# A change to a kernel

A Trainium2 kernel in raw Bass. Each change is traced through the code before it is run; then its result is given, and at the end why.

## The inputs

From the reference program:

~~~python
kernel_name = 'mk_decoder_preln_d2_seqx_r8_2c9508'
~~~

The reference program's inputs, by name, type and shape:

~~~text
x: float32 [32, 128, 128]
ctx_1024: float32 [32, 128, 128]
L0_attn_qkv_w: float32 [384, 128]
L0_attn_qkv_b: float32 [384]
L0_attn_out_w: float32 [128, 128]
L0_attn_out_b: float32 [128]
L0_attn_decay_alpha: float32 [16]
L0_xattn_Wq1: float32 [16, 128, 8]
L0_xattn_bq1: float32 [16, 8]
L0_xattn_Wk1: float32 [16, 128, 8]
L0_xattn_bk1: float32 [16, 8]
L0_xattn_Wv1: float32 [16, 128, 8]
L0_xattn_bv1: float32 [16, 8]
L0_xattn_Wo1: float32 [128, 128]
L0_xattn_bo1: float32 [128]
L0_xattn_Wq2: float32 [16, 128, 8]
L0_xattn_bq2: float32 [16, 8]
L0_xattn_Wk2: float32 [16, 128, 8]
L0_xattn_bk2: float32 [16, 8]
L0_xattn_Wv2: float32 [16, 128, 8]
L0_xattn_bv2: float32 [16, 8]
L0_xattn_Wo2: float32 [128, 128]
L0_xattn_bo2: float32 [128]
L0_ffn_gate_w: float32 [8, 128]
L0_ffn_gate_b: float32 [8]
L0_ffn_w1: float32 [8, 128, 512]
L0_ffn_b1: float32 [8, 512]
L0_ffn_w2: float32 [8, 512, 128]
L0_ffn_b2: float32 [8, 128]
L1_attn_Wq: float32 [8, 8]
L1_attn_Wk: float32 [8, 8]
L1_attn_Wv: float32 [8, 8]
L1_attn_W_out: float32 [128, 128]
L1_attn_b_out: float32 [128]
L1_ffn_Wg: float32 [128, 8]
L1_ffn_bg: float32 [8]
L1_ffn_W1: float32 [8, 128, 512]
L1_ffn_b1: float32 [8, 512]
L1_ffn_W2: float32 [8, 512, 128]
L1_ffn_b2: float32 [8, 128]
~~~

## The kernel

This version passes the check below. Parts that the changes do not touch are left out, as marked.

~~~python
from contextlib import ExitStack, contextmanager
import numpy as np
import concourse.bass as bass
from concourse import mybir
ALU = mybir.AluOpType
ACT = mybir.ActivationFunctionType
AX = mybir.AxisListType
F32 = mybir.dt.float32
BF16 = mybir.dt.bfloat16
U32 = mybir.dt.uint32
P = 128
NSEQ = 32
H = 16
HD = 8
GS = 2
NG = NSEQ // GS
GT = GS * P
RING = 4
HB = 4
NB = H // HB
EPS = 1e-5
DECAY = 0.9
NE = 8
FF = 512
FC = FF // P
CAP = 640
TB = 8
BT = NSEQ * P // TB
Q_PART = (0, 0, 0, 1, 1, 2)
K_PART = (0, 1, 2, 0, 1, 0)
PAIRS = len(Q_PART)
ROWS_QK = PAIRS * HD
ROWS_ALL = ROWS_QK + 2
def wait(eng, sem, count, most=None, unit=1):
    if isinstance(count, int):
        if most is not None:
            count = min(count, most)
        if count <= 0:
            return
    eng.wait_ge(sem, count * unit)
def settle(eng, passed):
    eng.sem_inc(passed, 1)
@contextmanager
def semaphores(nc):
    taken = []
    def take(name):
        taken.append(nc.alloc_semaphore(name))
        return taken[-1]
    yield take
    nc.clear_and_free_semaphores(taken)
    nc.all_engine_barrier()
def attention_stage(nc, name, X, w, scale, extra, q_from_h, kv_dram, h_out, hT, const, x_dram=None):
    with semaphores(nc) as take, ExitStack() as ctx:
        def sb(n, shape, dt=F32):
            return ctx.enter_context(nc.sbuf_tensor(f"{name}_{n}", shape, dt))
        def psum(n, shape):
            return ctx.enter_context(nc.psum_tensor(f"{name}_{n}", shape, F32))
        def sem(n):
            return take(f"{name}_{n}")
        own_kv = kv_dram is None
        ps_s = psum("ps_s", [P, 2, 512])
        ps_t = psum("ps_t", [P, 2, 512])
        ps_o = psum("ps_o", [P, NB, P])
        ps_x = psum("ps_x", [P, 512])
        ps_q = psum("ps_q", [P, 512])
        ps_e = psum("ps_e", [P, 512])
        wq, wk, wv, wo = (sb(k, [P, P]) for k in ("wq", "wk", "wv", "wo"))
        bq, bk = sb("bq", [P, 1]), sb("bk", [P, 1])
        bqs = sb("bqs", [P, 1])
# ... lines 70 to 74 left out
        vareps = sb("vareps", [P, GS])
        rstd = sb("rstd", [P, GS])
        xnT = sb("xnT", [P, GT])
        qf, kf = sb("qf", [P, GT]), sb("kf", [P, GT])
        rest = sb("rest", [P, GT])
        qp, kp = sb("qp", [P, 3, GT], BF16), sb("kp", [P, 3, GT], BF16)
        qst = sb("qst", [ROWS_ALL, RING, H, GT], BF16)
        kst = sb("kst", [ROWS_ALL, RING, H, GT], BF16)
        v1 = sb("v1", [P, RING, GS, H, 32])
        mx = sb("mx", [P, 2, H])
        mp = sb("mp", [H, 2, 2, P], BF16)
        pt = sb("pt", [P, NB, HB * P])
        osb = sb("osb", [P, GS, NB * P])
        rden = sb("rden", [P, H])
        on = sb("on", [P, GS, P])
        oT = sb("oT", [P, GT])
        passed_pool, passed_dve, passed_sync = sem("passed_pool"), sem("passed_dve"), sem("passed_sync")
        w_in = sem("w_in")
        bias_ready = sem("bias_ready")
        set_up = sem("set_up")
        in_dma = [sem(f"in_dma{k}") for k in range(6 if x_dram is not None else 2)]
        stats_a, stats_ready, var_ready, rstd_ready = sem("stats_a"), sem("stats_ready"), sem("var_ready"), sem("rstd_ready")
        xn_ready, xtr_done, xT_ready = sem("xn_ready"), sem("xtr_done"), sem("xT_ready")
        q_done, k_done, v_done = sem("q_done"), sem("k_done"), sem("v_done")
        qf_ready, kf_ready, v_ready = sem("qf_ready"), sem("kf_ready"), sem("v_ready")
        part, q_split, k_split = sem("part"), sem("q_split"), sem("k_split")
        stack_dma = [sem(f"stack_dma{k}") for k in range(RING)]
        s_ready, s_max = sem("s_ready"), sem("s_max")
        mtr_done, m_hi, m_split = sem("mtr_done"), sem("m_hi"), sem("m_split")
        m_dma = [sem(f"m_dma{k}") for k in range(2)]
        t_ready, p_ready, pv_done = sem("t_ready"), sem("p_ready"), sem("pv_done")
        o_copied, otr_done, den_ready, o_normed = sem("o_copied"), sem("otr_done"), sem("den_ready"), sem("o_normed")
        ontr_done, oT_ready, oproj_done, biased, x_done = sem("ontr_done"), sem("oT_ready"), sem("oproj_done"), sem("biased"), sem("x_done")
        N_W = 4 + (2 if w["bq"] is not None else 0) + (1 if w["bv"] is not None else 0) + 1
        def schedule(eng, body, engines_loop):
            for i in range(-4, 1):
                body(eng, i, i % RING, i // RING)
            with engines_loop(0, 3) as lap:
                for t in range(1, 1 + RING):
                    body(eng, lap * RING + t, t % RING, lap + t // RING)
            for i in range(1 + 3 * RING, NG + 1):
                body(eng, i, i % RING, i // RING)
        def wrap(g):
            return g if isinstance(g, int) else g % NG
        def seq_on(n):
            return not isinstance(n, int) or 0 <= n < NSEQ
        def group_on(g):
            return not isinstance(g, int) or 0 <= g < NG
        block = ctx.enter_context(nc.Block())
        @block.sync
        def _(sync):
            for tile, key in ((wq, "wq"), (wk, "wk"), (wv, "wv"), (wo, "wo")):
                sync.dma_start(tile[:, :], w[key]).then_inc(w_in, 16)
            if w["bq"] is not None:
                sync.dma_start(bq[:, :], w["bq"]).then_inc(w_in, 16)
                sync.dma_start(bk[:, :], w["bk"]).then_inc(w_in, 16)
            if w["bv"] is not None:
                sync.dma_start(bv[:, :], w["bv"].partition_broadcast(P)).then_inc(w_in, 16)
            if h_out:
                sync.dma_start(bo_col[:, :], w["bo"].rearrange("(a b) -> a b", b=1)).then_inc(w_in, 16)
            else:
                sync.dma_start(bo[:, :], w["bo"].partition_broadcast(P)).then_inc(w_in, 16)
            if x_dram is not None:
                for g in range(NG):
                    sync.dma_start(X[:, GS * g:GS * (g + 1), :],
                                   x_dram[GS * g:GS * (g + 1)].rearrange("s t d -> t s d")).then_inc(in_dma[min(g, 5)], 16)
            sync.wait_ge(set_up, 2)
            def body(sync, i, r, lap):
                p1, p2 = i + 4, i + 3
                if not own_kv and group_on(p1):
                    wait(sync, xtr_done, p1 - 1)
                    settle(sync, passed_sync)
                    sync.dma_start(xn[:, r % 2, :, :], kv_dram[bass.ds(wrap(p1) * GS, GS)].rearrange("s t d -> t s d")).then_inc(in_dma[r % 2], 16)
                if seq_on(2 * i + 2):
                    max_rows(sync, 2 * i + 2, 0, (r + 1) % RING)
                if group_on(p2):
                    slot = (r + 3) % RING
                    wait(sync, t_ready, (p2 - RING + 1) * GS * NB)
                    settle(sync, passed_sync)
                    wait(sync, q_split, p2 + 1)
                    for k in range(PAIRS):
                        sync.dma_start(qst[HD * k:HD * (k + 1), slot, :, :], qp[:, Q_PART[k], :]).then_inc(stack_dma[slot], 16)
                if seq_on(2 * i + 3):
                    max_rows(sync, 2 * i + 3, 1, (r + 1) % RING)
                if group_on(p2):
                    wait(sync, k_split, p2 + 1)
                    for k in range(PAIRS):
                        sync.dma_start(kst[HD * k:HD * (k + 1), slot, :, :], kp[:, K_PART[k], :]).then_inc(stack_dma[slot], 16)
            def max_rows(sync, m, s, slot):
                wait(sync, m_split, m + 1)
                settle(sync, passed_sync)
                for k in range(2):
                    sync.dma_start(qst[ROWS_QK + k:ROWS_QK + k + 1, slot, :, s * P:(s + 1) * P],
                                   mp[:, s, k, :]).then_inc(m_dma[s], 16)
            schedule(sync, body, sync.Fori)
        @block.gpsimd
        def _(pool):
            nc.gpsimd.memset(v1[:, :, :, :, :], 0.0).then_inc(part, 1)
            pool.wait_ge(part, 1)
            nc.gpsimd.memset(v1[:, :, :, :, HD:HD + 1], 1.0).then_inc(set_up, 1)
            pool.wait_ge(set_up, 1)
            nc.gpsimd.memset(kst[32:ROWS_ALL, :, :, :], 1.0).then_inc(set_up, 1)
            def split(pool, src, dst, ready, done, g, n0):
                wait(pool, ready, g + 1)
                settle(pool, passed_pool)
                nc.gpsimd.tensor_copy(dst[:, 0, :], src[:, :]).then_inc(part, 1)
                wait(pool, part, n0 + 1)
                nc.gpsimd.tensor_tensor(rest[:, :], src[:, :], dst[:, 0, :], ALU.subtract).then_inc(part, 1)
                wait(pool, part, n0 + 2)
                settle(pool, passed_pool)
                nc.gpsimd.tensor_copy(dst[:, 1, :], rest[:, :]).then_inc(part, 1)
                wait(pool, part, n0 + 3)
                nc.gpsimd.tensor_tensor(dst[:, 2, :], rest[:, :], dst[:, 1, :], ALU.subtract).then_inc(done, 1)
            def body(pool, i, r, lap):
                p1, p2 = i + 4, i + 3
                if group_on(p2):
                    prev = (r + 2) % RING
                    wait(pool, stack_dma[prev], lap + (r + 2) // RING + 1, unit=16 * 2 * PAIRS)
                    wait(pool, k_split, p2)
                    split(pool, qf, qp, qf_ready, q_split, p2, 1 + 6 * p2)
                    wait(pool, q_split, p2 + 1)
                    split(pool, kf, kp, kf_ready, k_split, p2, 1 + 6 * p2 + 3)
                if own_kv and group_on(p1):
                    wait(pool, stats_ready, p1 + 1)
                    settle(pool, passed_pool)
                    nc.gpsimd.tensor_scalar(vareps[:, :], stat[:, :, 1], EPS, None, ALU.add).then_inc(var_ready, 1)
                    wait(pool, var_ready, p1 + 1)
                    nc.gpsimd.tensor_tensor(rstd[:, :], vareps[:, :], const["minus_half"][:, 0:GS], ALU.pow).then_inc(rstd_ready, 1)
            schedule(pool, body, pool.Fori)
        @block.vector
        def _(dve):
            dve.wait_ge(w_in, 16 * N_W)
            if w["bq"] is not None:
                dve.tensor_scalar(bqs[:, :], bq[:, :], scale, None, ALU.mult).then_inc(bias_ready, 1)
            dve.wait_ge(set_up, 2)
            def smax(dve, m, s, c):
                wait(dve, s_ready, m * NB + c + 1)
                if c == 0:
                    wait(dve, mtr_done, m - 1)
                dve.tensor_reduce(mx[:, s, HB * c:HB * (c + 1)], ps_s[:, c % 2, :].rearrange("q (h k) -> q h k", h=HB),
                                  AX.X, ALU.max).then_inc(s_max, 1)
            def msplit(dve, m, s, uses):
                wait(dve, mtr_done, m + 1)
                wait(dve, m_dma[s], uses, unit=32)
                dve.tensor_scalar(mp[:, s, 0, :], ps_q[0:H, 0:P], -1.0, None, ALU.mult).then_inc(m_hi, 1)
                wait(dve, m_hi, m + 1)
                dve.scalar_tensor_tensor(out=mp[:, s, 1, :], in0=ps_q[0:H, 0:P], scalar=-1.0, in1=mp[:, s, 0, :],
                                         op0=ALU.mult, op1=ALU.subtract).then_inc(m_split, 1)
            def normalise(dve, n, s):
                wait(dve, otr_done, n + 1)
                heads = ps_e[:, :].rearrange("q (h e) -> q h e", e=32)
                dve.reciprocal(rden[:, :], heads[:, :, HD:HD + 1].rearrange("q h e -> q (h e)")).then_inc(den_ready, 1)
                wait(dve, den_ready, n + 1)
                dve.tensor_tensor(on[:, s, :].rearrange("q (h e) -> q h e", e=HD), heads[:, :, 0:HD],
                                  rden[:, :].unsqueeze(2).to_broadcast([P, H, HD]), ALU.mult).then_inc(o_normed, 1)
            def body(dve, i, r, lap):
                p1, p2 = i + 4, i + 3
                for s in range(GS):
                    m = 2 * i + 3 + s
                    for c in range(NB):
                        if seq_on(m):
                            smax(dve, m, (1 + s) % 2, c)
                        at = (s, c)
                        if at == (0, 0) and seq_on(2 * i - 2):
                            normalise(dve, 2 * i - 2, 0)
                        if at == (0, 1) and seq_on(2 * i + 2):
                            msplit(dve, 2 * i + 2, 0, i + 1)
                        if at == (0, 2) and own_kv and group_on(p1):
                            if x_dram is not None:
                                if isinstance(p1, int) and p1 < 5:
                                    dve.wait_ge(in_dma[p1], 16)
                                if isinstance(p1, int) and p1 == 4:
                                    dve.wait_ge(in_dma[5], 16 * (NG - 5))
                            wait(dve, xn_ready, GS * p1)
                            for j in range(GS):
                                dve.bn_stats(stat6[:, j, :], X[:, bass.ds(wrap(p1) * GS + j, 1), :].rearrange("t s d -> t (s d)")).then_inc(stats_a, 1)
                            for j in range(GS):
                                wait(dve, stats_a, GS * p1 + j + 1)
                                settle(dve, passed_dve)
                                op = dve.bn_aggr(stat[:, j, :], stat6[:, j, :])
                            op.then_inc(stats_ready, 1)
                        if at == (0, 3) and seq_on(2 * i - 1):
                            normalise(dve, 2 * i - 1, 1)
                        if at == (1, 0) and own_kv and group_on(p1):
                            wait(dve, rstd_ready, p1 + 1)
                            wait(dve, xtr_done, p1 - 1)
                            for j in range(GS):
                                dve.tensor_scalar(xn[:, r % 2, j, :], X[:, bass.ds(wrap(p1) * GS + j, 1), :].rearrange("t s d -> t (s d)"),
                                                  stat[:, j, 0:1], rstd[:, j:j + 1], ALU.subtract, ALU.mult).then_inc(xn_ready, 1)
                        if at == (1, 1) and seq_on(2 * i + 3):
                            msplit(dve, 2 * i + 3, 1, i + 1)
                        if at == (1, 1) and group_on(p2):
                            wait(dve, v_done, p2 + 1)
                            wait(dve, pv_done, (p2 - RING + 1) * GS * NB)
                            out = v1[:, (r + 3) % RING, :, :, 0:HD]
                            vals = ps_x[:, 0:GT].rearrange("t (s h e) -> t s h e", s=GS, e=HD)
                            if w["bv"] is not None:
                                for j in range(GS):
                                    op = dve.tensor_tensor(out[:, j], vals[:, j], bv[:, :].rearrange("t (h e) -> t h e", e=HD), ALU.add)
                            else:
                                op = dve.tensor_copy(out, vals)
                            op.then_inc(v_ready, 1)
                        if at == (1, 2) and group_on(i - 1) and not h_out:
                            g = i - 1
                            wait(dve, oproj_done, g + 1)
                            res = ps_e[:, 0:GT].rearrange("t (s d) -> t s d", s=GS)
                            dve.tensor_tensor(res, res, bo[:, :].unsqueeze(1).to_broadcast([P, GS, P]), ALU.add).then_inc(biased, 1)
                            wait(dve, biased, g + 1)
                            xg = X[:, bass.ds(g * GS, GS), :]
                            dve.tensor_tensor(xg, xg, res, ALU.add).then_inc(x_done, 1)
            schedule(dve, body, dve.Fori)
        @block.scalar
        def _(act):
            act.wait_ge(w_in, 16 * N_W)
            if w["bq"] is not None:
                act.wait_ge(bias_ready, 1)
            def exp_bank(act, n, c):
                wait(act, t_ready, n * NB + c + 1)
                wait(act, pv_done, (n - 1) * NB + c + 1)
                nc.scalar.activation(pt[:, c, :], ps_t[:, c % 2, :], ACT.Exp).then_inc(p_ready, 1)
            def copy_o(act, n, s):
                wait(act, pv_done, (n + 1) * NB)
                wait(act, otr_done, n - 1)
                nc.scalar.activation(osb[:, s, :], ps_o[:, :, :].rearrange("p b q -> p (b q)"), ACT.Identity).then_inc(o_copied, 1)
            def body(act, i, r, lap):
                p1, p2 = i + 4, i + 3
                for s in range(GS):
                    n = 2 * i + s
                    for c in range(NB):
                        if seq_on(n):
                            exp_bank(act, n, c)
                        at = (s, c)
                        if at == (0, 0) and seq_on(2 * i - 1):
                            copy_o(act, 2 * i - 1, 1)
                        if at == (0, 1) and group_on(p2):
                            wait(act, q_done, p2 + 1)
                            wait(act, q_split, p2)
                            nc.scalar.activation(qf[:, :], ps_q[:, 0:GT], ACT.Identity, scale=scale,
                                                 **({"bias": bqs[:, :]} if w["bq"] is not None else {})).then_inc(qf_ready, 1)
                        if at == (0, 3) and group_on(p2):
                            wait(act, k_done, p2 + 1)
                            wait(act, k_split, p2)
                            nc.scalar.activation(kf[:, :], ps_q[:, 0:GT], ACT.Identity,
                                                 **({"bias": bk[:, :]} if w["bq"] is not None else {})).then_inc(kf_ready, 1)
                        if at == (1, 0) and seq_on(2 * i):
                            copy_o(act, 2 * i, 0)
                        if at == (1, 1) and group_on(i - 1):
                            wait(act, ontr_done, i)
                            wait(act, oproj_done, i - 1)
                            nc.scalar.activation(oT[:, :], ps_e[:, 0:GT], ACT.Identity).then_inc(oT_ready, 1)
                        if at == (1, 2) and group_on(i - 1) and h_out:
                            wait(act, oproj_done, i)
                            nc.scalar.activation(hT[:, bass.ds((i - 1) * GT, GT)], ps_e[:, 0:GT], ACT.Identity,
                                                 bias=bo_col[:, :]).then_inc(x_done, 1)
                        if at == (1, 3) and group_on(p1):
                            wait(act, xtr_done, p1 + 1)
                            wait(act, v_done, p1)
                            nc.scalar.activation(xnT[:, :], ps_x[:, 0:GT], ACT.Identity).then_inc(xT_ready, 1)
            schedule(act, body, act.Fori)
        @block.tensor
        def _(pe):
            pe.wait_ge(w_in, 16 * N_W)
            def scores(pe, m, s, c, slot, uses):
                wait(pe, s_max, m * NB + c - 1)
                if c == 0:
                    wait(pe, stack_dma[slot], uses, unit=16 * 2 * PAIRS)
                if extra == "alibi":
                    pe.matmul(ps_s[:, c % 2, :], const["dist"][:, :], const["slope"][:, 0, HB * c:HB * (c + 1), :],
                              start=True, stop=False, skip_group_check=True)
                if extra == "causal":
                    pe.matmul(ps_s[:, c % 2, :], const["ident16"][:, :], const["mask_qk"][:, :, :],
                              start=True, stop=False, skip_group_check=True)
                for j in range(HB):
                    h = HB * c + j
                    op = pe.matmul(ps_s[:, c % 2, j * P:(j + 1) * P], qst[0:ROWS_QK, slot, h, s * P:(s + 1) * P],
                                   kst[0:ROWS_QK, slot, h, s * P:(s + 1) * P], start=extra is None, stop=True, skip_group_check=extra is not None)
                op.then_inc(s_ready, 1)
            def scores_t(pe, n, s, c, slot, i):
                wait(pe, p_ready, n * NB + c - 1)
                if c == 0:
                    wait(pe, m_dma[s], i + 1, unit=32)
                if extra == "alibi":
                    for k in range(3):
                        pe.matmul(ps_t[:, c % 2, :], const["dist"][:, :], const["slope"][:, k, HB * c:HB * (c + 1), :],
                                  start=k == 0, stop=False, skip_group_check=True)
                if extra == "causal":
                    pe.matmul(ps_t[:, c % 2, :], const["ident16"][:, :], const["mask_kq"][:, :, :],
                              start=True, stop=False, skip_group_check=True)
                for j in range(HB):
                    h = HB * c + j
                    op = pe.matmul(ps_t[:, c % 2, j * P:(j + 1) * P], kst[0:ROWS_ALL, slot, h, s * P:(s + 1) * P],
                                   qst[0:ROWS_ALL, slot, h, s * P:(s + 1) * P], start=extra is None, stop=True, skip_group_check=extra is not None)
                op.then_inc(t_ready, 1)
            def weigh(pe, n, s, c, slot, g):
                wait(pe, p_ready, n * NB + c + 1)
                if c == 0:
                    wait(pe, o_copied, n)
                    wait(pe, v_ready, g + 1)
                for j in range(HB):
                    op = pe.matmul(ps_o[32 * j:32 * (j + 1), c, :], v1[:, slot, s, HB * c + j, :],
                                   pt[:, c, j * P:(j + 1) * P], start=True, stop=True, tile_position=(0, 32 * j))
                op.then_inc(pv_done, 1)
            def body(pe, i, r, lap):
                p1, p2 = i + 4, i + 3
                for s in range(GS):
                    m, n = 2 * i + 3 + s, 2 * i + s
                    m_slot = (r + 1 + s) % RING
                    for c in range(NB):
# ... lines 383 to 391 left out
                        if at == (0, 0) and group_on(p2):
                            wait(pe, xT_ready, p2 + 1)
                            wait(pe, m_split, 2 * i + 2, NSEQ)
                            wait(pe, kf_ready, p2)
                            src = hT[:, bass.ds(p2 * GT, GT)] if q_from_h else xnT[:, :]
                            pe.matmul(ps_q[:, 0:GT], wq[:, :], src, start=True, stop=True).then_inc(q_done, 1)
                        if at == (0, 1) and seq_on(2 * i + 2):
                            transpose_max(pe, 2 * i + 2, 0, i)
                        if at == (0, 2) and group_on(p2):
                            wait(pe, m_split, 2 * i + 3, NSEQ)
                            wait(pe, qf_ready, p2 + 1)
                            pe.matmul(ps_q[:, 0:GT], wk[:, :], xnT[:, :], start=True, stop=True).then_inc(k_done, 1)
                        if at == (0, 2) and seq_on(2 * i - 1):
                            transpose_out(pe, 2 * i - 1, 1)
# ... lines 406 to 425 left out
                        if at == (1, 2) and group_on(p1):
                            if own_kv:
                                wait(pe, xn_ready, GS * (p1 + 1))
                            else:
                                wait(pe, in_dma[r % 2], 2 * lap + r // 2 + 3, unit=16)
                            wait(pe, v_ready, p1)
                            for j in range(GS):
                                op = pe.transpose(ps_x[:, j * P:(j + 1) * P], xn[:, r % 2, j, :], const["ident"][:, :])
                            op.then_inc(xtr_done, 1)
                        if at == (1, 3) and seq_on(2 * i):
                            wait(pe, x_done, i)
                            transpose_out(pe, 2 * i, 0)
            def transpose_max(pe, m, s, i):
                wait(pe, s_max, (m + 1) * NB)
                wait(pe, m_split, m)
                wait(pe, qf_ready if s == 0 else kf_ready, i + 4, NG)
                pe.transpose(ps_q[0:H, 0:P], mx[:, s, :], const["ident"][:, :]).then_inc(mtr_done, 1)
            def transpose_out(pe, n, s):
                wait(pe, o_copied, n + 1)
                wait(pe, o_normed, n)
                for b in range(NB):
                    op = pe.transpose(ps_e[:, b * P:(b + 1) * P], osb[:, s, b * P:(b + 1) * P], const["ident"][:, :])
                op.then_inc(otr_done, 1)
            schedule(pe, body, pe.Fori)
def setup_stage(nc, const, c, alpha):
    with semaphores(nc) as take, ExitStack() as ctx:
        def sb(n, shape, dt=F32):
            return ctx.enter_context(nc.sbuf_tensor(f"set_{n}", shape, dt))
        def sem(n):
            return take(f"set_{n}")
        dist, mask_qk, mask_kq = sb("dist", [P, P]), sb("mqk", [P, P]), sb("mkq", [P, P])
# ... lines 457 to 459 left out
        part, rest = sb("part", [P, 3, H], BF16), sb("rest", [P, 2, H])
# ... lines 461 to 463 left out
        def _(sync):
            sync.dma_start(const["ident"][:, :], c["ident"]).then_inc(landed, 16)
            sync.dma_start(dist[:, :], c["dist"]).then_inc(landed, 16)
            sync.dma_start(mask_qk[:, :], c["mask"]).then_inc(landed, 16)
            sync.dma_start(mask_kq[:, :], c["mask_t"]).then_inc(landed, 16)
            sync.dma_start(a[:, :], alpha.partition_broadcast(P)).then_inc(landed, 16)
            sync.wait_ge(landed, 80)
        @block.scalar
        def _(act):
            act.wait_ge(step, 1)
            nc.scalar.activation(low[:, :], neg[:, :], ACT.Exp).then_inc(act_step, 1)
            act.wait_ge(act_step, 1)
            nc.scalar.activation(neg[:, :], low[:, :], ACT.Ln, bias=1.0).then_inc(act_step, 1)
        @block.vector
        def _(dve):
            dve.memset(const["minus_half"][:, :], -0.5)
            dve.wait_ge(landed, 80)
            n = 0
            def then(op):
                nonlocal n
                n += 1
                op.then_inc(step, 1)
                dve.wait_ge(step, n)
            then(dve.scalar_tensor_tensor(out=neg[:, :], in0=a[:, :], scalar=-1.0, in1=a[:, :], op0=ALU.mult, op1=ALU.min))
            then(dve.tensor_scalar(pos[:, :], a[:, :], 0.0, None, ALU.max))
            dve.wait_ge(act_step, 2)
            then(dve.scalar_tensor_tensor(out=slope[:, :], in0=pos[:, :], scalar=-1.0, in1=neg[:, :], op0=ALU.mult, op1=ALU.subtract))
            then(dve.tensor_copy(part[:, 0, :], slope[:, :]))
            then(dve.tensor_tensor(rest[:, 0, :], slope[:, :], part[:, 0, :], ALU.subtract))
            then(dve.tensor_copy(part[:, 1, :], rest[:, 0, :]))
            then(dve.tensor_tensor(part[:, 2, :], rest[:, 0, :], part[:, 1, :], ALU.subtract))
            then(dve.tensor_copy(const["ident16"][:, :], const["ident"][:, :]))
            for k in range(3):
                then(dve.tensor_tensor(const["slope"][:, k, :, :], const["ident16"][:, :].unsqueeze(1).to_broadcast([P, H, P]),
                                       part[:, k, :].unsqueeze(2).to_broadcast([P, H, P]), ALU.mult))
            then(dve.tensor_copy(const["dist"][:, :], dist[:, :]))
            then(dve.tensor_copy(const["mask_qk"][:, :, :], mask_qk[:, :].unsqueeze(1).to_broadcast([P, HB, P])))
            then(dve.tensor_copy(const["mask_kq"][:, :, :], mask_kq[:, :].unsqueeze(1).to_broadcast([P, HB, P])))
def decay_stage(nc, X, ctx_dram, const, weights_dram):
    Q = 4
    with semaphores(nc) as take, ExitStack() as ctx:
        def sb(n, shape, dt=F32):
            return ctx.enter_context(nc.sbuf_tensor(f"decay_{n}", shape, dt))
# ... lines 507 to 513 left out
        ps_r = ctx.enter_context(nc.psum_tensor("decay_ps_r", [P, 2, Q * P], F32))
# ... lines 515 to 518 left out
        N = NSEQ // Q
        @block.sync
        def _(sync):
            sync.dma_start(weights[:, :], weights_dram).then_inc(w_in, 16)
            for g in range(N):
                wait(sync, squared, g - 1)
                sync.dma_start(c[:, g % 2, :, :], ctx_dram[Q * g:Q * (g + 1)].rearrange("s t d -> t s d")).then_inc(c_in[g % 2], 16)
        @block.scalar
        def _(act):
            for g in range(N):
                act.wait_ge(c_in[g % 2], 16 * (g // 2 + 1))
                wait(act, r_ready, g - 1)
                nc.scalar.activation(sq[:, g % 2, :], c[:, g % 2, :, :].rearrange("t s d -> t (s d)"), ACT.Square).then_inc(squared, 1)
        @block.tensor
        def _(pe):
            pe.wait_ge(w_in, 16)
            for g in range(N):
                wait(pe, squared, g + 1)
                wait(pe, multiplied, g - 1)
                pe.matmul(ps_r[:, g % 2, :], weights[:, :], sq[:, g % 2, :], start=True, stop=True).then_inc(r_ready, 1)
        @block.gpsimd
        def _(pool):
            for g in range(N):
                pool.wait_ge(stats_ready, g + 1)
                nc.gpsimd.tensor_scalar(vareps[:, :], stat[:, :, 1], EPS, None, ALU.add).then_inc(var_ready, 1)
                pool.wait_ge(var_ready, g + 1)
                nc.gpsimd.tensor_tensor(rstd[:, :], vareps[:, :], const["minus_half"][:, 0:Q], ALU.pow).then_inc(rstd_ready, 1)
        @block.vector
        def _(dve):
            for g in range(N):
                for j in range(Q):
                    dve.bn_stats(stat6[:, j, :], X[:, Q * g + j, :]).then_inc(stats_a, 1)
                wait(dve, xn_ready, Q * g)
                for j in range(Q):
                    dve.wait_ge(stats_a, Q * g + j + 1)
                    op = dve.bn_aggr(stat[:, j, :], stat6[:, j, :])
                op.then_inc(stats_ready, 1)
                dve.wait_ge(rstd_ready, g + 1)
                wait(dve, multiplied, g)
                for j in range(Q):
                    dve.tensor_scalar(xn[:, j, :], X[:, Q * g + j, :], stat[:, j, 0:1], rstd[:, j:j + 1],
                                      ALU.subtract, ALU.mult).then_inc(xn_ready, 1)
                dve.wait_ge(xn_ready, Q * (g + 1))
                dve.wait_ge(r_ready, g + 1)
                wait(dve, added, g)
                dve.tensor_tensor(prod[:, :, :], xn[:, :, :], ps_r[:, g % 2, :].rearrange("t (s d) -> t s d", s=Q), ALU.mult).then_inc(multiplied, 1)
                dve.wait_ge(multiplied, g + 1)
                dve.tensor_tensor(X[:, Q * g:Q * (g + 1), :], X[:, Q * g:Q * (g + 1), :], prod[:, :, :], ALU.add).then_inc(added, 1)
def ffn_stage(nc, name, X, w, const, top2):
    Q = 4
    N = NSEQ // Q
    with semaphores(nc) as take, ExitStack() as ctx:
        def sb(n, shape, dt=F32):
            return ctx.enter_context(nc.sbuf_tensor(f"{name}_{n}", shape, dt))
        def psum(n, shape):
            return ctx.enter_context(nc.psum_tensor(f"{name}_{n}", shape, F32))
        def sem(n):
            return take(f"{name}_{n}")
        w1, w2 = sb("w1", [P, NE, FF]), sb("w2", [P, NE, FC, P])
# ... lines 578 to 607 left out
        NPAIR = NE * TB
        @block.sync
        def _(sync):
            for tile, key in ((wg, "wg"), (tri, "tri"), (b1, "b1"), (b2, "b2")):
                sync.dma_start(tile[:, :] if len(tile.shape) == 2 else tile[:, :, :], w[key]).then_inc(w_in, 16)
            sync.dma_start(bg[:, :], w["bg"].partition_broadcast(P)).then_inc(w_in, 16)
            sync.dma_start(low[:, :, :].rearrange("p a b -> p (a b)"), w["low"].partition_broadcast(P)).then_inc(w_in, 16)
            sync.dma_start(w1[:, :, :], w["w1"].rearrange("e d f -> d e f")).then_inc(e_in, 16)
            for e in range(NE):
                sync.dma_start(w2[:, e, :, :], w["w2"][e].rearrange("(c f) d -> f c d", f=P)).then_inc(e_in, 16)
        @block.gpsimd
        def _(pool):
            for g in range(N):
                pool.wait_ge(stats_ready, g + 1)
                nc.gpsimd.tensor_scalar(vareps[:, :], stat[:, :, 1], EPS, None, ALU.add).then_inc(var_ready, 1)
                pool.wait_ge(var_ready, g + 1)
                nc.gpsimd.tensor_tensor(rstd[:, :], vareps[:, :], const["minus_half"][:, 0:Q], ALU.pow).then_inc(rstd_ready, 1)
        @block.tensor
        def _(pe):
            pe.wait_ge(w_in, 96)
            for g in range(N):
                pe.wait_ge(xn_ready, Q * (g + 1))
                wait(pe, xT_ready, g)
                for j in range(Q):
                    op = pe.transpose(ps_x[:, j * P:(j + 1) * P], xn[:, j, :], const["ident"][:, :])
                op.then_inc(xtr_done, 1)
                pe.wait_ge(xT_ready, g + 1)
                wait(pe, lg_ready, g)
                for j in range(Q):
                    at = (Q * g + j) * P
                    op = pe.matmul(ps_g[:, j * NE:(j + 1) * NE], xnT[:, at:at + P], wg[:, :], start=True, stop=True)
                op.then_inc(lg_done, 1)
            if not top2:
                pe.wait_ge(step, 100)
                pe.matmul(ps_c[:, :], tri16[:, :], best16[:, :, :].rearrange("t s e -> t (s e)"), start=True, stop=True)
                pe.matmul(ps_n[:, :], ones16[:, :], best16[:, :, :].rearrange("t s e -> t (s e)"), start=True, stop=True).then_inc(counted, 1)
            pe.wait_ge(gate_ready, 1)
            for g in range(N):
                wait(pe, gT_ready, g)
                for j in range(Q):
                    op = pe.transpose(ps_x[0:NE, j * P:(j + 1) * P], gate[:, Q * g + j, :], const["ident"][:, :])
                op.then_inc(gtr_done, 1)
                pe.wait_ge(gT_ready, g + 1)
                wait(pe, b2_added, g - 1)
                for j in range(Q):
                    op = pe.matmul(ps_y[:, g % 2, j * P:(j + 1) * P], gateT[:, Q * g + j, :], b2[:, :], start=True, stop=True)
                op.then_inc(b2_done, 1)
            pe.wait_ge(b2_added, N)
            pe.wait_ge(e_in, 16 * (1 + NE))
            def hidden(t, e, b):
                for c in range(FC):
                    wait(pe, h_ready, t * FC + c - 1)
                    pe.matmul(ps_h[:, c % 2, :], w1[:, e, c * P:(c + 1) * P], xnT[:, b * BT:(b + 1) * BT],
                              start=True, stop=True).then_inc(h_done, 1)
            def output(t, e):
                wait(pe, h_ready, (t + 1) * FC)
                wait(pe, y_added, (t - 1) * Q)
                for j in range(Q):
                    for c in range(FC):
                        op = pe.matmul(ps_y[:, t % 2, j * P:(j + 1) * P], hid[:, t % 2, c, j * P:(j + 1) * P], w2[:, e, c, :],
                                       start=c == 0, stop=c == FC - 1)
                op.then_inc(y_done, 1)
            for t in range(NPAIR):
                hidden(t, t // TB, t % TB)
                if t:
                    output(t - 1, (t - 1) // TB)
            output(NPAIR - 1, NE - 1)
        @block.scalar
        def _(act):
            for g in range(N):
                act.wait_ge(xtr_done, g + 1)
                nc.scalar.activation(xnT[:, g * Q * P:(g + 1) * Q * P], ps_x[:, :], ACT.Identity).then_inc(xT_ready, 1)
            act.wait_ge(step, 101)
            nc.scalar.activation(ex[:, :, :], ex[:, :, :], ACT.Exp).then_inc(ex_ready, 1)
            for g in range(N):
                act.wait_ge(gtr_done, g + 1)
                nc.scalar.activation(gateT[:, Q * g:Q * (g + 1), :].rearrange("e s t -> e (s t)"), ps_x[0:NE, :], ACT.Identity).then_inc(gT_ready, 1)
            act.wait_ge(w_in, 96)
            for t in range(NPAIR):
                for c in range(FC):
                    act.wait_ge(h_done, t * FC + c + 1)
                    wait(act, y_done, t - 1)
                    nc.scalar.activation(hid[:, t % 2, c, :], ps_h[:, c % 2, :], ACT.Gelu if top2 else ACT.Relu,
                                         bias=b1[:, t // TB, c:c + 1]).then_inc(h_ready, 1)
        @block.vector
        def _(dve):
            for g in range(N):
# ... lines 695 to 703 left out
                for j in range(Q):
                    dve.tensor_scalar(xn[:, j, :], X[:, Q * g + j, :], stat[:, j, 0:1], rstd[:, j:j + 1],
                                      ALU.subtract, ALU.mult).then_inc(xn_ready, 1)
                dve.wait_ge(w_in, 96)
                dve.wait_ge(lg_done, g + 1)
# ... lines 709 to 712 left out
            def then(op, by=1):
                nonlocal n
                n += by
                op.then_inc(step, by)
                dve.wait_ge(step, n)
# ... lines 718 to 764 left out
            for t in range(NPAIR):
# ... lines 766 to 768 left out
                for j in range(Q):
                    q = b * Q + j
                    dve.scalar_tensor_tensor(out=X[:, q, :], in0=ps_y[:, t % 2, j * P:(j + 1) * P], scalar=gate[:, q, e:e + 1],
                                             in1=X[:, q, :], op0=ALU.mult, op1=ALU.add).then_inc(y_added, 1)
def store_stage(nc, X, out):
    with semaphores(nc) as take, ExitStack() as ctx:
        stored = take("stored")
        block = ctx.enter_context(nc.Block())
        @block.sync
        def _(sync):
            sync.dma_start(out.rearrange("s t d -> t s d"), X[:, :, :]).then_inc(stored, 16)
            sync.wait_ge(stored, 16)
FFN_KEYS = ("wg", "bg", "w1", "b1", "w2", "b2")
def decoder(nc, a, out, stages=99):
    with ExitStack() as ctx:
        def sb(n, shape, dt=F32):
            return ctx.enter_context(nc.sbuf_tensor(n, shape, dt))
        X = sb("X", [P, NSEQ, P])
        const = {"ident": sb("ident", [P, P]), "ident16": sb("ident16", [P, P], BF16), "minus_half": sb("minus_half", [P, 8])}
        with ExitStack() as layer0:
            def sb0(n, shape, dt=F32):
                return layer0.enter_context(nc.sbuf_tensor(n, shape, dt))
# ... lines 791 to 798 left out
            def weights(stage):
                return {k: a.get(f"{stage}_{k}") for k in names}
# ... lines 801 to 816 left out
    def by_dim(wt):
        return wt.reshape(-1, H, HD).swapaxes(1, 2).reshape(-1, P)
# ... lines 819 to 855 left out
def kernel(**inputs):
    import concourse.bacc as _bacc
    from concourse.bass_utils import run_bass_kernel_spmd as _run
    nc = _bacc.Bacc("TRN2", target_bir_lowering=False, num_devices=1)
    arrays, args = {}, {}
    for name, a in lay_out(inputs).items():
        arrays[f"in_{name}"] = a
        args[name] = nc.dram_tensor(f"in_{name}", a.shape, mybir.dt.from_np(a.dtype), kind="ExternalInput").ap()
    out = nc.dram_tensor("out", (NSEQ, P, P), F32, kind="ExternalOutput").ap()
    decoder(nc, args, out)
    r = _run(nc, [arrays], core_ids=[0])
    return r.results[0]["out"]
~~~

## The check

Each version is built for the chip and then run in the instruction-level simulator with its race detector on. The run must end, and the outputs must be finite and agree with the reference within bounds. A version can fail by a data race, a semaphore race, a deadlock, NaN or inf, wrong values, a read of memory that it has not written, or a refusal by the build. The simulator fills memory that was never written with NaN and refuses most reads of bytes that still belong to an earlier tile.

## Change 1, to the kernel above

~~~diff
--- before.py
+++ after.py
@@ -30,7 +30,7 @@
 K_PART = (0, 1, 2, 0, 1, 0)
 PAIRS = len(Q_PART)
 ROWS_QK = PAIRS * HD
-ROWS_ALL = ROWS_QK + 2
+ROWS_MAX = P - 2
 def wait(eng, sem, count, most=None, unit=1):
     if isinstance(count, int):
         if most is not None:
@@ -78,11 +78,12 @@
         qf, kf = sb("qf", [P, GT]), sb("kf", [P, GT])
         rest = sb("rest", [P, GT])
         qp, kp = sb("qp", [P, 3, GT], BF16), sb("kp", [P, 3, GT], BF16)
-        qst = sb("qst", [ROWS_ALL, RING, H, GT], BF16)
-        kst = sb("kst", [ROWS_ALL, RING, H, GT], BF16)
+        qst = sb("qst", [P, RING, H, GT], BF16)
+        kst = sb("kst", [P, RING, H, GT], BF16)
         v1 = sb("v1", [P, RING, GS, H, 32])
         mx = sb("mx", [P, 2, H])
-        mp = sb("mp", [H, 2, 2, P], BF16)
+        mp = sb("mp", [P, 2, 2, H], BF16)
+        mpT = sb("mpT", [2 * H, 2, P], BF16)
         pt = sb("pt", [P, NB, HB * P])
         osb = sb("osb", [P, GS, NB * P])
         rden = sb("rden", [P, H])
@@ -100,7 +101,7 @@
         part, q_split, k_split = sem("part"), sem("q_split"), sem("k_split")
         stack_dma = [sem(f"stack_dma{k}") for k in range(RING)]
         s_ready, s_max = sem("s_ready"), sem("s_max")
-        mtr_done, m_hi, m_split = sem("mtr_done"), sem("m_hi"), sem("m_split")
+        mtr_done, m_hi, m_parts, m_split = sem("mtr_done"), sem("m_hi"), sem("m_parts"), sem("m_split")
         m_dma = [sem(f"m_dma{k}") for k in range(2)]
         t_ready, p_ready, pv_done = sem("t_ready"), sem("p_ready"), sem("pv_done")
         o_copied, otr_done, den_ready, o_normed = sem("o_copied"), sem("otr_done"), sem("den_ready"), sem("o_normed")
@@ -138,7 +139,7 @@
                 for g in range(NG):
                     sync.dma_start(X[:, GS * g:GS * (g + 1), :],
                                    x_dram[GS * g:GS * (g + 1)].rearrange("s t d -> t s d")).then_inc(in_dma[min(g, 5)], 16)
-            sync.wait_ge(set_up, 2)
+            sync.wait_ge(set_up, 4)
             def body(sync, i, r, lap):
                 p1, p2 = i + 4, i + 3
                 if not own_kv and group_on(p1):
@@ -163,63 +164,60 @@
             def max_rows(sync, m, s, slot):
                 wait(sync, m_split, m + 1)
                 settle(sync, passed_sync)
-                for k in range(2):
-                    sync.dma_start(qst[ROWS_QK + k:ROWS_QK + k + 1, slot, :, s * P:(s + 1) * P],
-                                   mp[:, s, k, :]).then_inc(m_dma[s], 16)
+                sync.dma_start(qst[ROWS_MAX:P, slot, :, s * P:(s + 1) * P], mpT[:, s, :]).then_inc(m_dma[s], 16)
             schedule(sync, body, sync.Fori)
         @block.gpsimd
         def _(pool):
-            nc.gpsimd.memset(v1[:, :, :, :, :], 0.0).then_inc(part, 1)
+            nc.gpsimd.memset(v1[:, :, :, :, :].bitcast(U32), 0).then_inc(part, 1)
             pool.wait_ge(part, 1)
             nc.gpsimd.memset(v1[:, :, :, :, HD:HD + 1], 1.0).then_inc(set_up, 1)
             pool.wait_ge(set_up, 1)
-            nc.gpsimd.memset(kst[32:ROWS_ALL, :, :, :], 1.0).then_inc(set_up, 1)
+            nc.gpsimd.memset(kst[:, 0:2, :, :], 1.0).then_inc(set_up, 1)
             def split(pool, src, dst, ready, done, g, n0):
                 wait(pool, ready, g + 1)
-                settle(pool, passed_pool)
-                nc.gpsimd.tensor_copy(dst[:, 0, :], src[:, :]).then_inc(part, 1)
-                wait(pool, part, n0 + 1)
                 nc.gpsimd.tensor_tensor(rest[:, :], src[:, :], dst[:, 0, :], ALU.subtract).then_inc(part, 1)
+                nc.gpsimd.tensor_tensor(dst[:, 1, :], src[:, :], dst[:, 0, :], ALU.subtract).then_inc(part, 1)
                 wait(pool, part, n0 + 2)
-                settle(pool, passed_pool)
-                nc.gpsimd.tensor_copy(dst[:, 1, :], rest[:, :]).then_inc(part, 1)
-                wait(pool, part, n0 + 3)
                 nc.gpsimd.tensor_tensor(dst[:, 2, :], rest[:, :], dst[:, 1, :], ALU.subtract).then_inc(done, 1)
             def body(pool, i, r, lap):
                 p1, p2 = i + 4, i + 3
-                if group_on(p2):
-                    prev = (r + 2) % RING
-                    wait(pool, stack_dma[prev], lap + (r + 2) // RING + 1, unit=16 * 2 * PAIRS)
-                    wait(pool, k_split, p2)
-                    split(pool, qf, qp, qf_ready, q_split, p2, 1 + 6 * p2)
-                    wait(pool, q_split, p2 + 1)
-                    split(pool, kf, kp, kf_ready, k_split, p2, 1 + 6 * p2 + 3)
                 if own_kv and group_on(p1):
                     wait(pool, stats_ready, p1 + 1)
                     settle(pool, passed_pool)
                     nc.gpsimd.tensor_scalar(vareps[:, :], stat[:, :, 1], EPS, None, ALU.add).then_inc(var_ready, 1)
                     wait(pool, var_ready, p1 + 1)
                     nc.gpsimd.tensor_tensor(rstd[:, :], vareps[:, :], const["minus_half"][:, 0:GS], ALU.pow).then_inc(rstd_ready, 1)
+                if group_on(p2):
+                    wait(pool, k_split, p2)
+                    split(pool, qf, qp, qf_ready, q_split, p2, 1 + 4 * p2)
+                    wait(pool, q_split, p2 + 1)
+                    split(pool, kf, kp, kf_ready, k_split, p2, 3 + 4 * p2)
             schedule(pool, body, pool.Fori)
         @block.vector
         def _(dve):
+            dve.memset(qst[:, :, :, :].bitcast(U32), 0).then_inc(set_up, 1)
+            dve.memset(kst[:, 2:4, :, :], 1.0).then_inc(set_up, 1)
             dve.wait_ge(w_in, 16 * N_W)
             if w["bq"] is not None:
                 dve.tensor_scalar(bqs[:, :], bq[:, :], scale, None, ALU.mult).then_inc(bias_ready, 1)
-            dve.wait_ge(set_up, 2)
+            dve.wait_ge(set_up, 4)
             def smax(dve, m, s, c):
                 wait(dve, s_ready, m * NB + c + 1)
                 if c == 0:
-                    wait(dve, mtr_done, m - 1)
+                    wait(dve, m_parts, m - 1)
                 dve.tensor_reduce(mx[:, s, HB * c:HB * (c + 1)], ps_s[:, c % 2, :].rearrange("q (h k) -> q h k", h=HB),
                                   AX.X, ALU.max).then_inc(s_max, 1)
-            def msplit(dve, m, s, uses):
+            def msplit(dve, m, s):
+                wait(dve, s_max, (m + 1) * NB)
+                wait(dve, mtr_done, m - 1)
+                dve.tensor_scalar(mp[:, s, 0, :], mx[:, s, :], -1.0, None, ALU.mult).then_inc(m_hi, 1)
+                wait(dve, m_hi, m + 1)
+                dve.scalar_tensor_tensor(out=mp[:, s, 1, :], in0=mx[:, s, :], scalar=-1.0, in1=mp[:, s, 0, :],
+                                         op0=ALU.mult, op1=ALU.subtract).then_inc(m_parts, 1)
+            def mcopy(dve, m, s, uses):
                 wait(dve, mtr_done, m + 1)
-                wait(dve, m_dma[s], uses, unit=32)
-                dve.tensor_scalar(mp[:, s, 0, :], ps_q[0:H, 0:P], -1.0, None, ALU.mult).then_inc(m_hi, 1)
-                wait(dve, m_hi, m + 1)
-                dve.scalar_tensor_tensor(out=mp[:, s, 1, :], in0=ps_q[0:H, 0:P], scalar=-1.0, in1=mp[:, s, 0, :],
-                                         op0=ALU.mult, op1=ALU.subtract).then_inc(m_split, 1)
+                wait(dve, m_dma[s], uses, unit=16)
+                dve.tensor_copy(mpT[:, s, :], ps_q[0:2 * H, 0:P // 2].bitcast(BF16)).then_inc(m_split, 1)
             def normalise(dve, n, s):
                 wait(dve, otr_done, n + 1)
                 heads = ps_e[:, :].rearrange("q (h e) -> q h e", e=32)
@@ -237,9 +235,11 @@
                         at = (s, c)
                         if at == (0, 0) and seq_on(2 * i - 2):
                             normalise(dve, 2 * i - 2, 0)
-                        if at == (0, 1) and seq_on(2 * i + 2):
-                            msplit(dve, 2 * i + 2, 0, i + 1)
-                        if at == (0, 2) and own_kv and group_on(p1):
+                        if at == (0, 0) and seq_on(2 * i + 2):
+                            msplit(dve, 2 * i + 2, 0)
+                        if at == (0, 2) and seq_on(2 * i + 2):
+                            mcopy(dve, 2 * i + 2, 0, i + 1)
+                        if at == (0, 1) and own_kv and group_on(p1):
                             if x_dram is not None:
                                 if isinstance(p1, int) and p1 < 5:
                                     dve.wait_ge(in_dma[p1], 16)
@@ -261,8 +261,10 @@
                             for j in range(GS):
                                 dve.tensor_scalar(xn[:, r % 2, j, :], X[:, bass.ds(wrap(p1) * GS + j, 1), :].rearrange("t s d -> t (s d)"),
                                                   stat[:, j, 0:1], rstd[:, j:j + 1], ALU.subtract, ALU.mult).then_inc(xn_ready, 1)
-                        if at == (1, 1) and seq_on(2 * i + 3):
-                            msplit(dve, 2 * i + 3, 1, i + 1)
+                        if at == (1, 0) and seq_on(2 * i + 3):
+                            msplit(dve, 2 * i + 3, 1)
+                        if at == (1, 2) and seq_on(2 * i + 3):
+                            mcopy(dve, 2 * i + 3, 1, i + 1)
                         if at == (1, 1) and group_on(p2):
                             wait(dve, v_done, p2 + 1)
                             wait(dve, pv_done, (p2 - RING + 1) * GS * NB)
@@ -296,6 +298,8 @@
                 wait(act, pv_done, (n + 1) * NB)
                 wait(act, otr_done, n - 1)
                 nc.scalar.activation(osb[:, s, :], ps_o[:, :, :].rearrange("p b q -> p (b q)"), ACT.Identity).then_inc(o_copied, 1)
+            def parts_free(act, p2, r, lap):
+                wait(act, stack_dma[(r + 2) % RING], lap + (r + 2) // RING + 1, unit=16 * 2 * PAIRS)
             def body(act, i, r, lap):
                 p1, p2 = i + 4, i + 3
                 for s in range(GS):
@@ -309,13 +313,18 @@
                         if at == (0, 1) and group_on(p2):
                             wait(act, q_done, p2 + 1)
                             wait(act, q_split, p2)
-                            nc.scalar.activation(qf[:, :], ps_q[:, 0:GT], ACT.Identity, scale=scale,
-                                                 **({"bias": bqs[:, :]} if w["bq"] is not None else {})).then_inc(qf_ready, 1)
+                            parts_free(act, p2, r, lap)
+                            for dst in (qf[:, :], qp[:, 0, :]):
+                                op = nc.scalar.activation(dst, ps_q[:, 0:GT], ACT.Identity, scale=scale,
+                                                          **({"bias": bqs[:, :]} if w["bq"] is not None else {}))
+                            op.then_inc(qf_ready, 1)
                         if at == (0, 3) and group_on(p2):
                             wait(act, k_done, p2 + 1)
                             wait(act, k_split, p2)
-                            nc.scalar.activation(kf[:, :], ps_q[:, 0:GT], ACT.Identity,
-                                                 **({"bias": bk[:, :]} if w["bq"] is not None else {})).then_inc(kf_ready, 1)
+                            for dst in (kf[:, :], kp[:, 0, :]):
+                                op = nc.scalar.activation(dst, ps_q[:, 0:GT], ACT.Identity,
+                                                          **({"bias": bk[:, :]} if w["bq"] is not None else {}))
+                            op.then_inc(kf_ready, 1)
                         if at == (1, 0) and seq_on(2 * i):
                             copy_o(act, 2 * i, 0)
                         if at == (1, 1) and group_on(i - 1):
@@ -346,13 +355,13 @@
                               start=True, stop=False, skip_group_check=True)
                 for j in range(HB):
                     h = HB * c + j
-                    op = pe.matmul(ps_s[:, c % 2, j * P:(j + 1) * P], qst[0:ROWS_QK, slot, h, s * P:(s + 1) * P],
-                                   kst[0:ROWS_QK, slot, h, s * P:(s + 1) * P], start=extra is None, stop=True, skip_group_check=extra is not None)
+                    op = pe.matmul(ps_s[:, c % 2, j * P:(j + 1) * P], qst[0:ROWS_MAX, slot, h, s * P:(s + 1) * P],
+                                   kst[0:ROWS_MAX, slot, h, s * P:(s + 1) * P], start=extra is None, stop=True, skip_group_check=extra is not None)
                 op.then_inc(s_ready, 1)
             def scores_t(pe, n, s, c, slot, i):
                 wait(pe, p_ready, n * NB + c - 1)
                 if c == 0:
-                    wait(pe, m_dma[s], i + 1, unit=32)
+                    wait(pe, m_dma[s], i + 1, unit=16)
                 if extra == "alibi":
                     for k in range(3):
                         pe.matmul(ps_t[:, c % 2, :], const["dist"][:, :], const["slope"][:, k, HB * c:HB * (c + 1), :],
@@ -362,8 +371,8 @@
                               start=True, stop=False, skip_group_check=True)
                 for j in range(HB):
                     h = HB * c + j
-                    op = pe.matmul(ps_t[:, c % 2, j * P:(j + 1) * P], kst[0:ROWS_ALL, slot, h, s * P:(s + 1) * P],
-                                   qst[0:ROWS_ALL, slot, h, s * P:(s + 1) * P], start=extra is None, stop=True, skip_group_check=extra is not None)
+                    op = pe.matmul(ps_t[:, c % 2, j * P:(j + 1) * P], kst[:, slot, h, s * P:(s + 1) * P],
+                                   qst[:, slot, h, s * P:(s + 1) * P], start=extra is None, stop=True, skip_group_check=extra is not None)
                 op.then_inc(t_ready, 1)
             def weigh(pe, n, s, c, slot, g):
                 wait(pe, p_ready, n * NB + c + 1)
@@ -436,10 +445,10 @@
                             wait(pe, x_done, i)
                             transpose_out(pe, 2 * i, 0)
             def transpose_max(pe, m, s, i):
-                wait(pe, s_max, (m + 1) * NB)
+                wait(pe, m_parts, m + 1)
                 wait(pe, m_split, m)
                 wait(pe, qf_ready if s == 0 else kf_ready, i + 4, NG)
-                pe.transpose(ps_q[0:H, 0:P], mx[:, s, :], const["ident"][:, :]).then_inc(mtr_done, 1)
+                pe.transpose(ps_q[0:2 * H, 0:P // 2].bitcast(BF16), mp[:, s, :, :].rearrange("q k h -> q (k h)"), const["ident16"][:, :]).then_inc(mtr_done, 1)
             def transpose_out(pe, n, s):
                 wait(pe, o_copied, n + 1)
                 wait(pe, o_normed, n)
~~~

### Trace

1. The hunks, in order.
- `ROWS_ALL` (50) goes; `ROWS_MAX = P - 2` (126) comes.
- `qst`, `kst` grow to 128 partitions; `mp` becomes [128,2,2,16]; `mpT` [32,2,128] is new.
- Semaphore `m_parts` is new.
- Sync waits `set_up` at 4, not 2.
- `max_rows` becomes one DMA into rows 126:128.
- Pool: `v1` is zeroed as U32, `kst[:, 0:2]` is filled with ones, `split` shrinks to three instructions, `part` counts change, and the rstd work moves ahead of the splits.
- DVE: new memsets of `qst` and `kst[:, 2:4]`, each incrementing `set_up`; `msplit` reads `mx`; `mcopy` is new; some places in the loop move.
- ACT: `parts_free` is new, and a second activation writes `qp[:, 0]` or `kp[:, 0]`.
- PE: scores use 126 rows, transposed scores 128, `m_dma` counts by 16, and the max transpose is bf16 into `ps_q` under a bitcast.

2. Space. `qst` and `kst` take 4·16·256·2 = 32 KiB per partition before and after, since fewer partitions reserve the same bytes. `mp` falls from 1024 B to 128 B and `mpT` adds 512 B. Space closes.

3. Values of the new rows. Does widening change the scores? Rows 48 to 125 of `qst` are zero from the DVE memset. The same rows of `kst` are 1.0: slots 0 and 1 from Pool, slots 2 and 3 from DVE. The products are 0. Rows 126 and 127 of `kst` are 1.0, and the same rows of `qst` get the two parts of minus the max. All rows are written before use: sync waits `set_up` 4 before any stack DMA, and PE waits for that DMA. Closed.

4. `max_rows`. The destination `qst[126:128, slot, :, 128 cols]` is 2·16·128 = 4096 elements; the source `mpT[:, s, :]` is 32·128 = 4096. The transpose takes "q k h -> q (k h)", so `mpT` row 16k+h is part k of head h. The destination walks row k, then h, then column, which is the same order. One DMA gives 16, and both waiters now use `unit=16`. For m = 2 (i = 0), `mcopy` waits for 1·16, which is the DMA of m = 0. `scores_t` for n = 0 (i = 0) waits 16. Counts agree.

5. The transpose into PSUM. Is a bf16 output legal? The Trainium skill's PSUM page says that transposes write the input dtype uncast, and that 1- or 2-byte elements go in pairs which land correctly when the run is unit-step, even and 4-byte aligned. Here 128 bf16 elements start at column 0. `mcopy` reads PSUM at bf16, which that page allows at any element-aligned address. The identity is `ident16`, bf16 like `mp`. Closed.

6. The `mx`/`mp` chain. `smax` of m at c = 0 waits `m_parts` m-1, so m-2, the last user of the same half of `mx`, has been split. `msplit` waits all `s_max` of m, and `mtr_done` m-1, so the transpose of m-2 has read `mp[:, s]`. The second part waits `m_hi` m+1. `transpose_max` waits `m_parts` m+1 and `m_split` m. `ps_q` is then read only by `mcopy`, whose `m_split` is what wq and wk wait on. Orders hold.

7. A deadlock through the moved `mcopy`? PE's wk matmul at (0, 2) waits `m_split` 2i+3, which is `mcopy(2i+2)` at DVE's (0, 2), behind `smax` of bank 2 of m = 2i+3. That needs `scores` for c = 2 issued ahead of wk. The score calls lie in left-out lines; with them at the head of each c, as DVE's body is laid out, it is satisfied. Statistics at (0, 1) need only `xn_ready` and the input DMA, so Pool's earlier `stats_ready` wait does not depend on its own splits of that trip. No cycle shows in the printed lines.

8. The splits. `part` starts at 1 from the `v1` memset and each group adds 4. For p2 = 0, q uses n0 = 1 and waits 3; k uses n0 = 3 and waits 5. For p2 = 1 these are 7 and 9. For p2 = 15, 63 and 65. `dst[:, 1] = bf16(src - dst0)` equals the former copy of `rest`.
Who protects `qp`, `kp` from DMAs still reading? `parts_free` at i = 0, r = 0: slot 2, count 0+0+1 = 1, that is 192, all twelve DMAs of group 2. At i = -3 it is slot 3 with count 0, skipped. `kp` is written later on the same ACT queue, and Pool follows through `qf_ready` and `kf_ready`. The increment sits on the second activation; the ScalarE queue is strict FIFO per the PSUM page, and Pool's reader waits on the later one. Closed as far as printed.

9. `set_up`. Before, Pool alone incremented it: the ones of `v1` gave 1, `kst` gave 2. Pool's middle wait is kept:
`nc.gpsimd.memset(v1[:, :, :, :, HD:HD + 1], 1.0).then_inc(set_up, 1)`
`pool.wait_ge(set_up, 1)`
Now DVE also does, at the head of its block:
`dve.memset(qst[:, :, :, :].bitcast(U32), 0).then_inc(set_up, 1)`
`dve.memset(kst[:, 2:4, :, :], 1.0).then_inc(set_up, 1)`
Nothing precedes those two on DVE, so no wait orders them against Pool. There are four increments from two engines. The waits at 4 by sync and DVE need them all and are unambiguous. Pool's wait at 1 does not: Pool's own `v1` memset, or DVE's `qst` memset, can satisfy it. Does an order save it? DVE's `set_up` 4 wait comes after its memsets, `w_in` is between DVE and sync, and `part` is private to Pool. None orders DVE's first increment after Pool's wait.

10. Does the ambiguity corrupt data? Pool's next memset writes `kst[:, 0:2]`, disjoint from `v1` and from DVE's `kst[:, 2:4]`, and the final counts still need all four. So memory stays correct. The fault is the wait itself, which different increments can meet.

11. Other semaphores. `m_parts` and `m_split` are incremented by DVE alone, `mtr_done` by PE alone, `part` by Pool alone, each `m_dma` by one DMA at a time. None repeats the defect.

12. Weighing. Arithmetic, space, operand legality and ring counts hold; the left-out body lines leave a little doubt about order in PE. The one firm finding is step 9: it is met in the first instructions of the first attention stage, on every schedule, because the two engines' increments are unordered however they are timed. The forecast is a semaphore race on `set_up`.

Verdict before the run: it fails with a semaphore race (chance of passing: 14 in 100).

### Result

The version failed with a semaphore race.

~~~text
SemaphoreRace: Pool (I-387) waits for semaphore $105 alibi_set_up >= 1, which can be met by DVE (I-575) (incremented it to 1) and also by Pool (I-385) (incremented it to 3): on hardware the wait may pass after either.
~~~

## Trying a fix

Step 9 found it. Pool's `pool.wait_ge(set_up, 1)` met DVE's I-575, which took `alibi_set_up` to 1, though Pool's I-385 took it only to 3. The next memset writes `kst[:, 0:2]`, not `v1`, so the intermediate wait protects nothing and can go; the waits at 4 stay.

~~~diff
--- before.py
+++ after.py
@@ -172,5 +172,4 @@
             pool.wait_ge(part, 1)
             nc.gpsimd.memset(v1[:, :, :, :, HD:HD + 1], 1.0).then_inc(set_up, 1)
-            pool.wait_ge(set_up, 1)
             nc.gpsimd.memset(kst[:, 0:2, :, :], 1.0).then_inc(set_up, 1)
             def split(pool, src, dst, ready, done, g, n0):
~~~

The remaining waits on `set_up`, by sync and DVE, ask for 4, the sum of all four increments, so no subset can meet them. The two Pool memsets now unordered write different tensors, and the overlapping `v1` memsets stay separated by `part`. No count changes. The remaining risk is a fault hidden behind this early stop: the moved `mcopy` and `parts_free` depend on left-out lines of the loop bodies. A pass is the likelier outcome. Chance of passing: 79 in 100.

The patched version passed the check.

The run confirms that without `pool.wait_ge(set_up, 1)` no race is reported and the rest of the change passes; the patched version was not run on a chip. The patch cures the fault by dropping the ambiguous wait and adds no order. It gives up only Pool's wait for the ones in `v1` before `kst[:, 0:2]`, which are different tensors.

## Why change 1 failed

Where every increment is 1, as here, a wait for at least a count is safe from an increment that it did not count when that increment is ordered after the wait or after the increments that it counted. The checker's message applies that rule. Before the change Pool alone incremented `set_up`, so 1 could only mean its own `v1` memset.

By the code only the checker objects here: an early release lets Pool start a memset disjoint from the others, and both waits at 4 still need all four increments (not run on a chip).

The trace in hindsight. The forecast was right. Step 9 decided it, and step 10 rightly found no corruption. A false claim, harmless here: step 7 says the statistics "need only `xn_ready` and the input DMA", but `bn_aggr` also waits on `stats_a`, which DVE's own `bn_stats` increments. The recounts hold: `part` waits 3, 5, 7, 9, 63, 65 and `parts_free` 192. Step 7 rested on left-out score calls; the patched version, sharing that order, passed, so that doubt about deadlock is settled for the simulator. Step 12's "first attention stage" rests on a left-out stage order; the message names only `alibi_set_up`.

To carry over. When an increment is added on a second engine, list every wait on that semaphore: where every increment is 1, one below the full count is safe if each increment that it does not count is ordered after the wait or after the increments that it counts.
